# A change to a kernel

A Trainium2 kernel in raw Bass. Each change is traced through the code before it is run; then its result is given, and at the end why.

## The inputs

The reference program's inputs, by name, type and shape:

~~~text
x: float32 [3125, 32]
src: int32 [100000]
dst: int32 [100000]
edge_attr_4: float32 [100000, 4]
L0_gnn_W1: float32 [64, 64]
L0_gnn_b1: float32 [64]
L0_gnn_W2: float32 [64, 128]
L0_gnn_b2: float32 [128]
L0_gnn_W3: float32 [128, 64]
L0_gnn_b3: float32 [64]
L0_gnn_W4: float32 [64, 32]
L0_gnn_b4: float32 [32]
L2_gnn_weight: float32 [32, 32]
L2_gnn_bias: float32 [32]
L3_gnn_Wl1: float32 [32, 256]
L3_gnn_Wr1: float32 [32, 256]
L3_gnn_att1: float32 [8, 32]
L3_gnn_b1: float32 [32]
L3_gnn_g1: float32 [32]
L3_gnn_be1: float32 [32]
L3_gnn_Wl2: float32 [32, 256]
L3_gnn_Wr2: float32 [32, 256]
L3_gnn_att2: float32 [8, 32]
L3_gnn_b2: float32 [32]
L3_gnn_g2: float32 [32]
L3_gnn_be2: float32 [32]
L3_gnn_Wl3: float32 [32, 256]
L3_gnn_Wr3: float32 [32, 256]
L3_gnn_att3: float32 [8, 32]
L3_gnn_b3: float32 [32]
L3_gnn_g3: float32 [32]
L3_gnn_be3: float32 [32]
~~~

## The kernel

This version passes the check below. Parts that the changes do not touch are left out, as marked.

~~~python
from contextlib import ExitStack
import numpy as np
import concourse.bass as bass
from concourse import mybir
ALU = mybir.AluOpType
ACT = mybir.ActivationFunctionType
AX = mybir.AxisListType
F32 = mybir.dt.float32
BF16 = mybir.dt.bfloat16
I32 = mybir.dt.int32
F16 = mybir.dt.float16
P = 128
# ... lines 13 to 20 left out
SLOTS = 2 * STEPS
G = SLOTS // 8
# ... lines 23 to 26 left out
H = 8
HC = H * C
LAYERS = 3
PIECES = 16
PIECE = 4
CHUNK = PIECES * PIECE
CHUNKS = SLOTS // CHUNK
Q = SLOTS // PIECES
LAG = 10
# ... lines 36 to 46 left out
ZC = HC + H
HK = C + 1
PC = H * HK
NT = -(-(W * P) // 512)
YT = -(-2 * W // 4)
assert G % 4 == 0 and SLOTS % CHUNK == 0 and Q % 4 == 0 and G == 8 * CHUNKS
def build(nc, x, edge_blocks, L0, W_gcn, b_gcn, gat, out):
    with ExitStack() as ctx:
        def sb(name, shape, dt=F32):
            return ctx.enter_context(nc.sbuf_tensor(name, shape, dt))
        def sem(name):
            return ctx.enter_context(nc.semaphore(name))
        ps = ctx.enter_context(nc.psum_tensor("ps", [P, 8, 512], F32))
# ... lines 60 to 63 left out
        X = sb("X", [P, W, C])
# ... lines 65 to 83 left out
        xT = sb("xT", [P, 2, 512])
        ident = sb("ident", [P, P])
        identb = sb("identb", [P, P], BF16)
        iota = sb("iota", [P, P])
        ones = sb("ones", [P, P])
        w1 = sb("w1", [P, P])
        w2 = sb("w2", [P, 2, P])
        w3 = sb("w3", [P, HID])
        w4 = sb("w4", [HID, C])
        bcol = sb("bcol", [P, 2])
        b3row = sb("b3row", [P, HID])
        b4row = sb("b4row", [P, C])
        wg = sb("wg", [C, C])
        bgrow = sb("bgrow", [P, C])
        wcat = [sb(f"wcat{l}", [P, 2, ZC]) for l in range(LAYERS)]
# ... lines 99 to 105 stand in the diff
        zeros = sb("zeros", [P, P], BF16)
        lself = sb("lself", [P, W, H])
        bn = sb("bn", [P, 3, C])
        ahead = sb("ahead", [1, 2, H, PIECES + 1])
        behind = sb("behind", [1, 2, H, PIECES + 1])
        state = sb("state", [1, 2, H, PIECES + 1])
        staterow = sb("staterow", [1, 2, P])
        carrycol = sb("carrycol", [P, 2])
        anyF = sb("anyF", [P, CHUNKS])
        anyR = sb("anyR", [P, CHUNKS])
        firsts = sb("firsts", [1, 2, CHUNKS])
        first_hot = sb("first_hot", [P, CHUNKS])
        first_old = sb("first_old", [P, CHUNKS])
        lane = sb("lane", [P, 1])
# ... lines 120 to 129 left out
        powers = [nodecol[:, 2, :], nodecol[:, 4, :], nodecol[:, 2, :], nodecol[:, 7, :], nodecol[:, 2, :]] \
            + [bn[:, 1, :]] * LAYERS + [nodecol[:, 2, :]]
# ... lines 132 to 159 left out
        sltmp = xT[:, :, :].rearrange("p a b -> p (a b)")[:, 0:SLOTS]
# ... lines 161 to 178 left out
        prodself = o0[:, 0:W * HC].rearrange("p (w c) -> p w c", w=W)
# ... lines 180 to 185 left out
        rz = o2[:, 0:2048].rearrange("p (k c) -> p k c", k=4)
        xs = o2[:, 2048:2048 + 2 * CHUNK * HK].rearrange("p (a n j c) -> p a n j c", a=2, n=8, j=8)
        endmax = o0[:, 512:1024]
        ysum = o2[:, 0:W * HC].rearrange("p (w k) -> p w k", w=W)
        yself = o1[:, 0:W * HC].rearrange("p (w k) -> p w k", w=W)
        yT = o0
        XT, Z, LG, PB, AG, MISC = 0, 1, 3, 4, 5, 7
        x_in, x_zeroed, zeros_made = sem("x_in"), sem("x_zeroed"), sem("zeros_made")
        exp_asked, exp_done = sem("exp_asked"), sem("exp_done")
        weights_in, weights_zeroed = sem("weights_in"), sem("weights_zeroed")
# ... lines 196 to 203 left out
        slots_turned = sem("slots_turned")
        slots_copied = sem("slots_copied")
        flags_spread = sem("flags_spread")
        flags_turned = sem("flags_turned")
        flags_copied = sem("flags_copied")
        table_ready = sem("table_ready")
        table_stored = sem("table_stored")
        idx_made = sem("idx_made")
        gathered = [sem(f"gathered{b}") for b in range(2)]
        hot_made, hotb_made = sem("hot_made"), sem("hotb_made")
        hot_stored = [sem(f"hot_stored{b}") for b in range(2)]
        hot_in = [sem(f"hot_in{q}") for q in range(2)]
        firsts_made, firsts_spread = sem("firsts_made"), sem("firsts_spread")
# ... lines 217 to 223 stand in the diff
        weight_made, fall_made, fdiag_made = sem("weight_made"), sem("fall_made"), sem("fdiag_made")
        weight_turned, lasts_turned, endmax_copied = sem("weight_turned"), sem("lasts_turned"), sem("endmax_copied")
        fall_spread, self_added = sem("fall_spread"), sem("self_added")
        pm_made, att_summed, att_added = sem("pm_made"), sem("att_summed"), sem("att_added")
        hot_turned = sem("hot_turned")
        turned_made = sem("turned_made")
        turned_stored = [sem(f"turned_stored{b}") for b in range(2)]
        turned_in = [sem(f"turned_in{b}") for b in range(2)]
        xwin_in = [sem(f"xwin_in{b}") for b in range(2)]
        xd_summed = sem("xd_summed")
        x_turned = sem("x_turned")
        xT_copied = sem("xT_copied")
        h1_summed, h1_made = sem("h1_summed"), sem("h1_made")
# ... lines 237 to 279 left out
        n_gat = {3 + l: l for l in range(LAYERS)}
# ... lines 281 to 308 left out
        def _(pool):
# ... lines 310 to 327 left out
            for l in range(LAYERS):
# ... lines 329 to 354 left out
        def sp_attention(sp, l):
# ... lines 356 to 377 left out
            for u in range(G + LAG):
                if u + 2 < G:
                    rows_for(u + 2)
                if 0 <= u + 2 - LAG < G:
                    hot_for(u + 2 - LAG)
# ... lines 383 to 398 left out
        def _(sp):
# ... lines 400 to 406 left out
            sp.dma_start(X[:, 0:W - 1, :], x[0:(W - 1) * P, :].rearrange("(w p) c -> p w c", p=P)).then_inc(x_in, 16)
            sp.dma_start(X[0:LAST, W - 1, :], x[(W - 1) * P:N, :]).then_inc(x_in, 16)
# ... lines 409 to 419 left out
            for l in range(LAYERS):
                store_table(sp, 3 + l)
                sp_attention(sp, l)
            sp.wait_ge(table_ready, 4 + LAYERS)
            sp.dma_start(out[0:(W - 1) * P, :].rearrange("(w p) c -> p w c", p=P), X[:, 0:W - 1, :]).then_inc(out_stored, 16)
            sp.dma_start(out[(W - 1) * P:N, :], X[0:LAST, W - 1, :]).then_inc(out_stored, 16)
            sp.wait_ge(out_stored, 32)
        weights = [
            (w1[0:C, 0:HID], L0[0][C:2 * C, :]), (w1[2 * C:3 * C, HID:P], L0[0][C:2 * C, :]),
            (w1[C:2 * C, 0:HID], L0[0][0:C, :]), (w1[3 * C:4 * C, HID:P], L0[0][0:C, :]),
            (w1less[C:2 * C, :], L0[0][C:2 * C, :]), (w1less[3 * C:4 * C, :], L0[0][C:2 * C, :]),
            (w2[0:HID, 0, :], L0[2]), (w2[HID:P, 1, :], L0[2]), (w3[:, :], L0[4]), (w4[:, :], L0[6]),
# ... lines 432 to 437 left out
        for l, (Wl, Wr, att, bias, gamma, beta) in enumerate(gat):
            flat = att.rearrange("h c -> (h c)")
            weights += [(wcat[l][k * C:(k + 1) * C, k // 2, 0:HC], (Wl, Wr)[k % 2]) for k in range(4)]
            weights += [(attblk[l][hh * C:(hh + 1) * C, t, 3 * H + 4 * t + hh:3 * H + 4 * t + hh + 1],
                         att[4 * t + hh, :].rearrange("(p a) -> p a", a=1))
                        for t in range(2) for hh in range(4)]
            weights += [(wsum[l][:, 0:HC], Wr), (attrow[l][:, :], flat.partition_broadcast(P))]
# ... lines 445 to 447 left out
        def act_pass0(act):
# ... lines 449 to 454 left out
            def front2(i, b):
                act.wait_ge(x_turned, 2 * i + b + 3)
                act.activation(xT[:, b, :], ps[:, 3, :], ACT.Copy).then_inc(xT_copied, 1)
# ... lines 458 to 464 left out
            def back(i, b):
                g = 2 * i + b
                act.wait_ge(h1_summed, g + 1)
                act.activation(h1, ps[:, 4, :], ACT.Relu, bias=bcol[:, 0:1]).then_inc(h1_made, 1)
            def back2(i, b):
                g = 2 * i + b
                act.wait_ge(h2_summed, g + 1)
                act.activation(h2, ps[:, 5:7, :].rearrange("p k c -> p (k c)"), ACT.Relu, bias=bcol[:, 1:2]
# ... lines 473 to 479 left out
                    widen(*f, behind is not None)
                if ahead:
                    front(*ahead)
            pipelined_by_three(act, steps)
        def act_attention(act, l):
            def keep(g):
                act.wait_ge(gathered[g % 2], 128 * ((1 + l) * HALF + g // 2 + 1))
                act.activation(xs[:, (g // 8) % 2, g % 8, :, 0:C], rows[:, g % 2, :, 0:C], ACT.Copy).then_inc(xs_kept, 1)
            def turn(g):
                act.wait_ge(x_made, 4 * (l * G + g + 1))
                act.activation(xT[:, g % 2, :], ps[:, XT, :], ACT.Copy).then_inc(xt_ready, 1)
            def leaky(g, t):
                act.wait_ge(z_summed, 4 * (l * G + g) + 2 * t + 2)
# ... lines 493 to 499 stand in the diff
                    act.wait_ge(att_summed, 4 * (l * G + k - 1))
                to = px[k % 2].rearrange("p (a j) c -> p a j c", a=2)
                act.activation(to[:, :, :, PC:PC + H],
                               endmax.rearrange("p (j a r) -> p a j r", j=4, a=2)[:, :, :, H * n:H * n + H],
                               ACT.Copy).then_inc(pm_made, 1)
            keep(0)
            turn(0)
            for u in range(G + LAG):
                phase, done = u % 8, u // 8 - 1
                if phase == 0 and 0 <= done < CHUNKS:
                    act.wait_ge(l_summed, 4 * (l * G + 8 * done + 8))
                    act.activation(lg, ps[:, LG, :], ACT.Copy).then_inc(lg_copied, 1)
                if phase == 2 and 0 <= done < CHUNKS:
                    act.wait_ge(lasts_turned, l * CHUNKS + done + 1)
                    act.activation(endmax, ps[:, MISC, :], ACT.Copy).then_inc(endmax_copied, 1)
                    act.wait_ge(endmax_copied, l * CHUNKS + done + 1)
                    weights_of(8 * done)
                if u < G:
                    leaky(u, 0)
                k = u + 1 - LAG
                if 0 <= k < G and k % 8 != 0:
                    weights_of(k)
                if u < G:
                    leaky(u, 1)
                if phase == 1 and 0 <= done < CHUNKS:
                    act.wait_ge(d_made, l * CHUNKS + done + 1)
                    act.activation(weight, weight, ACT.Exp).then_inc(weight_made, 1)
                    act.wait_ge(e_made, l * CHUNKS + done + 1)
# ... lines 528 to 531 left out
        def act_degree(act):
            for g in range(G):
# ... lines 534 to 536 left out
                for j in range(8):
                    last_ = act.activation(srchot[:, b, j, 0:P], iota[:, :], ACT.Abs, bias=src_b[:, 8 * g + j:8 * g + j + 1])
                last_.then_inc(src_abs, 1)
                act.wait_ge(src_abs, g + 1)
                act.activation(srchot[:, b, :, 0:P], srchot[:, b, :, 0:P], ACT.Relu, bias=ones[:, 0:1], scale=-1.0
                               ).then_inc(src_hot, 1)
        def act_small(act, n, rows_, to):
            act.wait_ge(small_turned, n + 1)
            for k in range(NT):
                c = min(512, W * P - 512 * k)
                act.activation(to[0:rows_, 512 * k:512 * k + c], ps[0:rows_, k, 0:c], ACT.Copy
                               ).then_inc(small_copied, 1)
        def act_root(act, n):
            act.wait_ge(root_asked, n + 1)
# ... lines 551 to 557 stand in the diff
                act.wait_ge(flags_turned, n + 1)
                tile = (newF, newR)[n // (Q // 4)]
                k = n % (Q // 4)
                act.activation(tile[:, 4 * k:4 * k + 4, :].rearrange("p g e -> p (g e)"), ps[:, n % 8, :], ACT.Copy
                               ).then_inc(flags_copied, 1)
            act_pass0(act)
            act_small(act, 0, HID, nodeT)
            for n in range(2):
                act_root(act, n)
            act_degree(act)
            for n in range(2, 4):
                act_root(act, n)
            act_small(act, 1, C, nodeT)
            act_root(act, 4)
            for l in range(LAYERS):
# ... lines 573 to 581 left out
            act_root(act, 5 + LAYERS)
# ... lines 583 to 598 left out
        def pe_pass0(pe):
# ... lines 600 to 612 left out
            def back_a(i, b):
                g = 2 * i + b
                pe.wait_ge(xT_copied, g + 1)
                pe.matmul(ps[:, 4, :], w1[:, :], xT[:, b, :], start=True, stop=True).then_inc(h1_summed, 1)
            def back_b(i, b):
                pe.wait_ge(h1_made, 2 * i + b + 1)
                for q in range(2):
                    mm = pe.matmul(ps[:, 5 + q, :], w2[:, q, :], h1, start=True, stop=True)
# ... lines 621 to 642 left out
        def pe_convolution(pe, pas):
            base, dbase = (pas - 1) * NP, (pas - 1) * ND
            def read(i):
# ... lines 646 to 650 left out
                for j in range(2):
                    at = (2 * (i % 4) + j) * P
                    for k in range(FOLD):
                        n = len(range(k, W, FOLD)) * C
                        for s in range(3):
                            mm = pe.matmul(ps[:, GB + i % 2, 224 * j:224 * j + n], bt[b][:, k, at:at + P],
                                           tabparts[:, k::FOLD, (2 + s) * C:(3 + s) * C],
                                           start=(k == 0 and s == 0), stop=(k == FOLD - 1 and s == 2),
                                           skip_group_check=True)
# ... lines 660 to 683 left out
            def degree(g):
                pe.wait_ge(src_hot, g + 1)
                pe.wait_ge(grp_hot, g + 1)
                for j in range(8):
                    mm = pe.matmul(ps[:, DEG, 0:W], srchot[:, g % 2, j, 0:P], srchot[:, g % 2, j, P:P + W],
                                   start=False, stop=False, skip_group_check=True)
                mm.then_inc(degree_step, 1)
            pe.wait_ge(table_ready, pas + 1)
            if pas == 1:
                pe.wait_ge(zeros_made, 1)
                pe.wait_ge(grp_hot, 1)
                pe.matmul(ps[:, DEG, 0:W], zeros[:, 0:P], zeros[:, 0:W], start=True, stop=False, skip_group_check=True)
# ... lines 696 to 707 left out
            if pas == 1:
                pe.matmul(ps[:, DEG, 0:W], zeros[:, 0:P], zeros[:, 0:W], start=False, stop=True,
                          skip_group_check=True).then_inc(degree_summed, 1)
        def pe_attention(pe, l):
            def rows_in(g):
# ... lines 713 to 715 left out
                pe.wait_ge(xwin_in[b], 64 * ((l + 1) * HALF + g // 2 + 1))
                pe.wait_ge(gathered[b], 128 * ((1 + l) * HALF + g // 2 + 1))
                for j in range(4):
                    for s in range(3):
                        for side in range(2):
                            q, at = 64 * side, 4 * side + j
                            m1 = pe.matmul(ps[q:q + C, XT, j * P:(j + 1) * P],
                                           rowparts[b][:, at, 2 * C + s * C:2 * C + (s + 1) * C], identb[:, :],
                                           start=(s == 0), stop=(s == 2))
                            m2 = pe.matmul(ps[q + C:q + 2 * C, XT, j * P:(j + 1) * P],
                                           xwin[:, b, 2 * side + j // 2, s * C:(s + 1) * C],
                                           turned[:, b, at * P:(at + 1) * P], start=(s == 0), stop=(s == 2))
                            if j == 3 and s == 2:
                                m1.then_inc(x_made, 1)
# ... lines 730 to 754 stand in the diff
                    pe.wait_ge(hot_in[b], 32 * (l * HALF + k // 2 + 1))
                    pe.wait_ge(pm_made, l * G + k + 1)
                pe.wait_ge(px_made, 2 * (l * G + k) + side + 1)
                pe.wait_ge(att_added, 4 * (l * G + k) + 2 * side)
                for i in range(2):
                    for j in range(2):
                        mm = pe.matmul(ps[:, AG + i, 0:PC + H], hot[:, b, 4 * side + 2 * i + j, :],
                                       px[b][:, 4 * side + 2 * i + j, :], start=(j == 0), stop=(j == 1))
                    mm.then_inc(att_summed, 1)
            pe.wait_ge(zn_read, (l + 1) * W)
            rows_in(0)
            for u in range(G + LAG):
                phase, done, k = u % 8, u // 8 - 1, u - LAG
                at = l * CHUNKS + done
                ends = 0 <= done < CHUNKS
                if u < G:
                    z_half(u, 0)
                if 0 <= k < G:
                    sums_half(k, 0)
                if phase == 2 and ends and done > 0:
                    pe.wait_ge(fdiag_made, at + 1)
# ... lines 776 to 782 stand in the diff
                    rows_in(u + 1)
                if phase == 0 and ends:
                    pe.wait_ge(heads_made, at + 1)
                    for m, col in enumerate((upto[:, 511:512], anyF[:, done:done + 1], most_[:, 0:1],
                                             anyR[:, done:done + 1])):
                        pe.transpose(ps[0:1, MISC, m * P:(m + 1) * P], col, ident[:, :]).then_inc(tails_turned, 1)
                if phase == 1 and ends:
                    pe.wait_ge(weight_made, at + 1)
                    if at > 0:
                        pe.wait_ge(px_made, 2 * (l * G + 8 * done))
                    for m in range(4):
                        mm = pe.transpose(ps[:, PB, m * P:(m + 1) * P], weight[:, m * P:(m + 1) * P], ident[:, :])
                    mm.then_inc(weight_turned, 1)
# ... lines 796 to 820 left out
        def pe_self_sums(pe, l):
            for w in range(W):
                if w >= 8:
                    pe.wait_ge(zn_read, l * W + w - 7)
                pe.matmul(ps[:, w % 8, 0:ZC], nodeC[0:C, w * P:(w + 1) * P], wsum[l][:, :],
# ... lines 826 to 846 left out
        def _(pe):
# ... lines 848 to 878 left out
            pe.matmul(ps[:, 2, 0:2 * CHUNKS], ones[0:1, :], firsts[:, :, :].rearrange("p a b -> p (a b)"),
# ... lines 880 to 882 left out
            for l in range(LAYERS):
                pe_small(pe, 2 + l, X, C, None, nodeC)
# ... lines 885 to 889 left out
        def down(ap, k):
            return ap.unsqueeze(1).broadcast_to([ap.shape[0], k, ap.shape[1]])
        @block.vector
        def _(v):
            chain = [0]
            def link(ins):
                chain[0] += 1
                ins.then_inc(linked, 1)
                v.wait_ge(linked, chain[0])
            def tt(o, a, b, op):
                link(v.tensor_tensor(o, a, b, op))
            def ts(o, a, s1, s2, op0, op1=ALU.bypass):
                link(v.tensor_scalar(o, a, s1, s2, op0, op1))
            def stt(o, a, s_, b, op0, op1):
                link(v.scalar_tensor_tensor(o, a, s_, b, op0, op1))
            def cp(o, a):
                link(v.tensor_copy(o, a))
            asked = [0]
            def rsqrt():
# ... lines 909 to 913 left out
                link(v.reciprocal(r_, r_))
                tt(t_, x_, r_, ALU.mult)
                tt(t_, t_, r_, ALU.mult)
                ts(t_, t_, -0.5, 1.5, ALU.mult, ALU.add)
                tt(x_, r_, t_, ALU.mult)
            def layernorm(of):
                mean, var = nodecol[:, 1, :], nodecol[:, 2, :]
                link(v.tensor_reduce(mean, of, AX.X, ALU.add))
                ts(mean, mean, 1.0 / C, None, ALU.mult)
                tt(T2[:, :, :], of, wide(mean, C), ALU.subtract)
                tt(rest[:, :, :], T2[:, :, :], T2[:, :, :], ALU.mult)
                link(v.tensor_reduce(var, rest[:, :, :], AX.X, ALU.add))
                ts(var, var, 1.0 / C, EPS, ALU.mult, ALU.add)
                rsqrt()
                tt(X[:, :, :], T2[:, :, :], wide(var, C), ALU.mult)
            def give_table(of):
                hi, mid, lo = (tabparts[:, :, (2 + k) * C:(3 + k) * C] for k in range(3))
                cp(tab[:, :, 0:C], of)
                cp(hi, of)
                tt(T2[:, :, :], of, hi, ALU.subtract)
                cp(mid, T2[:, :, :])
                tt(T2[:, :, :], T2[:, :, :], mid, ALU.subtract)
                cp(lo, T2[:, :, :])
                v.sem_inc(table_ready, 1)
            def out_parts():
                return [(slice(0, 16), ps[:, 7, :].rearrange("p (w c) -> p w c", c=C)),
                        (slice(16, W), ps[:, 0, 0:(W - 16) * C].rearrange("p (w c) -> p w c", c=C))]
            def make_hot(i, b, to, made, line=iota[:, :]):
                v.tensor_tensor(to[:, b, :, :], wide(dloc[:, bass.ds(16 * i + 8 * b, 8)], P),
                                down(line, 8), ALU.is_equal).then_inc(made, 1)
            def add_steps(pas, i, b, banks, cols, between=()):
                g = pas * G + 2 * i + b
                code = v.value_load(packed[0:1, bass.ds(2 * i + b, 1)], min_val=0, max_val=(1 << 20) - 1)
                windows = [window_of(v, code, k) for k in range(4)]
                v.wait_ge(agg_summed, g + 1)
                for k, w in enumerate(windows):
                    at = acc[:, bass.ds(w, 1), 0:cols].rearrange("p a c -> p (a c)")
                    v.wait_ge(acc_added, 4 * g + k + 1)
# ... lines 952 to 958 stand in the diff
            v.memset(zeros[:, :], 0.0).then_inc(zeros_made, 1)
            v.wait_ge(edges_in, 32)
            v.wait_ge(x_zeroed, 2)
            cp(dst_all, dst_i)
            for w in range(1, W):
                link(v.tensor_scalar(junk, dst_all, float(P * w), 0.0, ALU.is_lt, ALU.add, accum_out=win[:, 0, w:w + 1]))
            v.sem_inc(counts_made, 1)
            before, blk0, blk1, steps, some = (win[:, k, :] for k in range(1, 6))
            ends, starts, shift, incr = (win[:, k, :] for k in range(6, 10))
            link(v.memset(before[:, 0:1], 0.0))
            link(v.memset(before[:, W:W + 1], float(E)))
            v.wait_ge(counts_summed, 1)
            cp(before[:, 1:W], ps[:, 0, 0:W - 1])
            cp(win_i[:, 0, :], before)
            ts(win_i[:, 0, :], win_i[:, 0, :], 8, None, ALU.arith_shift_right)
            cp(blk0, win_i[:, 0, :])
            ts(win_i[:, 1, :], before, float(BLOCK - 1), None, ALU.add)
            ts(win_i[:, 1, :], win_i[:, 1, :], 8, None, ALU.arith_shift_right)
            cp(blk1, win_i[:, 1, :])
# ... lines 978 to 981 left out
            link(v.tensor_tensor_scan(ends[:, 0:W], ones[:, 0:W], steps[:, 0:W], 0.0, ALU.mult, ALU.add))
            link(v.memset(starts[:, 0:1], 0.0))
            cp(starts[:, 1:W + 1], ends[:, 0:W])
            tt(shift, blk0, starts, ALU.subtract)
            tt(incr[:, 0:W], shift[:, 1:W + 1], shift[:, 0:W], ALU.subtract)
            link(v.memset(step_win, 0.0))
            cp(step_blk, step_no)
            for w in range(W):
                ts(step_tmp, step_no, ends[:, w:w + 1], None, ALU.is_ge)
                tt(step_win, step_win, step_tmp, ALU.add)
                stt(step_blk, step_tmp, incr[:, w:w + 1], step_blk, ALU.mult, ALU.add)
            ts(step_blk, step_blk, float(BLOCKS - 1), 0.0, ALU.min, ALU.max)
            cp(block_no[:, :], step_blk[:, STEPS:STEPS + 4])
            v.sem_inc(steps_made, 1)
            ts(step_tmp, step_win, float(W - 1), None, ALU.min)
            quad = step_tmp[0:1, 0:STEPS].rearrange("p (g k) -> p g k", k=4)
            code = win[0:1, :, :].rearrange("p a b -> p (a b)")[:, 0:G]
            stt(code, quad[:, :, 3], 32.0, quad[:, :, 2], ALU.mult, ALU.add)
            stt(code, code, 32.0, quad[:, :, 1], ALU.mult, ALU.add)
            stt(code, code, 32.0, quad[:, :, 0], ALU.mult, ALU.add)
            cp(packed[:, :], code)
            pairs = step_tmp[0:1, 0:STEPS].rearrange("p (c a n k) -> p c a n k", c=CHUNKS, a=2, n=8)
            code = code.rearrange("p (c n) -> p c n", n=8)
            stt(code, pairs[:, :, 1, :, 1], 32.0, pairs[:, :, 1, :, 0], ALU.mult, ALU.add)
            stt(code, code, 32.0, pairs[:, :, 0, :, 1], ALU.mult, ALU.add)
            stt(code, code, 32.0, pairs[:, :, 0, :, 0], ALU.mult, ALU.add)
            cp(packed2[:, :].rearrange("p (c n) -> p c n", n=8), code)
            v.wait_ge(blocks_in, 64)
            for g in range(4):
                cp(blocks_f[:, g, :], blocks_i[:, g, :])
            v.sem_inc(blocks_floated, 1)
            for g in range(4):
                ts(r_int, blocks_i[:, g, 0:BLOCK], SPAN - 1, None, ALU.bitwise_and)
                cp(r_half[:, g, :], r_int)
            v.sem_inc(r_made, 1)
            for g in range(4):
                ns = min(P, STEPS - P * g)
                for r, to in enumerate((src, dstf, prevf, nextf)):
                    v.wait_ge(slots_turned, 2 * g + r // 2 + 1)
                    for hf in range(2):
                        k = (r % 2) * 2 + hf
                        cp(to.rearrange("p (s f) -> p s f", f=2)[:, P * g:P * g + ns, hf],
                           ps[:, 2 * g + r // 2, k * P:k * P + ns])
            stt(dloc[:, :].rearrange("p (s f) -> p s f", f=2), wide(step_win[:, 0:STEPS], 2), -float(P),
                dstf.rearrange("p (s f) -> p s f", f=2), ALU.mult, ALU.add)
            ts(sltmp, dloc[:, :], 0.0, None, ALU.is_ge)
            stt(valid, dloc[:, :], float(P - 1), sltmp, ALU.is_le, ALU.mult)
            ts(gone, valid, 1.0, BIG, ALU.subtract, ALU.mult)
            tt(prevf, dstf, prevf, ALU.not_equal)
            tt(last, dstf, nextf, ALU.not_equal)
            for flag, to in ((prevf, spreads[0]), (last, spreads[1])):
                of = flag.rearrange("p (c r q) -> p c q r", c=CHUNKS, r=PIECES)
                to = to.rearrange("p (c q) r h -> p c q r h", c=CHUNKS)
                for q in range(PIECE):
                    ts(to[:, :, q, :, :], of[:, :, q, :].unsqueeze(3).broadcast_to([P, CHUNKS, PIECES, H]), -BIG, None,
                       ALU.mult)
            v.sem_inc(flags_spread, 1)
            cp(idx[:, :], src)
            v.sem_inc(idx_made, 1)
            slint = sltmp.bitcast(I32)
            cp(slint, src)
            ts(slint, slint, 7, None, ALU.arith_shift_right)
            cp(src_a, slint)
            stt(src_b, src_a, float(P), src, ALU.mult, ALU.subtract)
            tt(src_a, src_a, gone, ALU.add)
            cp(slint, src)
            ts(slint, slint, 9, None, ALU.arith_shift_right)
            cp(grp, slint)
            for k in range(FOLD):
                ts(lanes[:, k:k + 1], lane[:, 0:1], float(P * k), None, ALU.add)
            v.wait_ge(weights_in, 16 * len(weights))
            for q in (1, 3):
                at = w1[q * C:(q + 1) * C, (q // 2) * HID:(q // 2 + 1) * HID]
# ... lines 1055 to 1062 stand in the diff
            v.wait_ge(table_stored, 16)
            v.wait_ge(flags_copied, 2 * Q // 4)
            link(v.memset(acc[:, :, 0:HID + 1], 0.0))
            link(v.memset(h3[:, :, HID:HID + 1], 1.0))
            def bias0(i, b):
                g = 2 * i + b
                v.wait_ge(h3_summed, g + 1)
                v.tensor_tensor(h3[:, :, 0:HID], ps[:, 7, :].rearrange("p (j c) -> p j c", j=8),
                                down(b3row[:, :], 8), ALU.add).then_inc(h3_biased, 1)
                v.wait_ge(h3_biased, g + 1)
                v.tensor_scalar(h3[:, :, 0:HID], h3[:, :, 0:HID], 0.0, None, ALU.max).then_inc(h3_made, 1)
            def steps0(ahead, f, k, behind):
                if ahead:
                    if k:
# ... lines 1077 to 1091 left out
            cp(count, acc[:, :, HID])
            ts(most, count, 1.0, None, ALU.max)
            link(v.reciprocal(inv, most))
            cp(rs, most)
            ts(empty[:, :], count, 0.0, -BIG, ALU.is_equal, ALU.mult)
            v.wait_ge(small_summed, 1)
            tt(T1[:, :, :], wide(count, C), down(b4row[:, :], W), ALU.mult)
# ... lines 1099 to 1101 left out
            tt(T1[:, :, :], T1[:, :, :], X[:, :, :], ALU.add)
            layernorm(T1[:, :, :])
            rsqrt()
            ts(dis, count, 0.0, None, ALU.is_gt)
            tt(dis, dis, rs, ALU.mult)
            summed = acc[:, :, GROUPS * C:(GROUPS + 1) * C]
            def gcn(pas):
                base, dbase = (pas - 1) * NP, (pas - 1) * ND
                link(v.memset(acc[:, :, 0:GROUPS * C], 0.0))
                cp(ps[:, IOTA, 0:P], iota[:, :])
# ... lines 1112 to 1120 left out
                def stationary(d, k):
# ... lines 1122 to 1124 left out
                    if k == 0:
# ... lines 1126 to 1130 left out
                        link(v.tensor_tensor(gmask[:, b, :, :], wide(grp[:, 8 * g:8 * g + 8], GROUPS),
                                             down(iota[:, 0:GROUPS], 8), ALU.is_equal))
# ... lines 1133 to 1146 left out
                def plain_one_hot(p_):
# ... lines 1148 to 1150 left out
                    v.tensor_tensor(hotb[:, at % 2, :, :], wide(dloc[:, 8 * g:8 * g + 8], P), down(ps[:, IOTA, 0:P], 8),
# ... lines 1152 to 1158 left out
                def degree_groups(g):
                    if g >= 2:
                        v.wait_ge(degree_step, g - 1)
                    v.tensor_tensor(srchot[:, g % 2, :, P:P + W], wide(src_a[:, 8 * g:8 * g + 8], W),
                                    down(ps[:, IOTA, 0:W], 8), ALU.is_equal).then_inc(grp_hot, 1)
# ... lines 1164 to 1171 left out
                    if kind == "dense":
                        stationary(dbase + i // 4 + 1, i % 4)
                        pick(i)
                        if i > 0:
                            add_dense(i - 1)
                    else:
                        plain_one_hot(i + 1)
                        add_plain(i)
                    while pas == 1 and counted < G and (counted - 2) * len(ITEMS) < (n + 1) * G:
                        degree_groups(counted)
                        counted += 1
                add_dense(NS - 1)
                v.wait_ge(*order[0])
                link(v.tensor_reduce(summed, acc[:, :, 0:GROUPS * C].rearrange("p w (k c) -> p w c k", k=GROUPS), AX.X, ALU.add))
# ... lines 1186 to 1199 stand in the diff
                ts(attrow[l][:, :], attrow[l][:, :], 0.8, None, ALU.mult)
            gcn(1)
            tt(T1[:, :, :], summed, wide(dis, C), ALU.mult)
            tt(T1[:, :, :], T1[:, :, :], X[:, :, :], ALU.add)
            layernorm(T1[:, :, :])
            v.wait_ge(degree_summed, 1)
            ts(out_rs, ps[:, 7, 0:W], 1.0, None, ALU.max)
            rsqrt()
            tt(T1[:, :, :], X[:, :, :], wide(out_rs, C), ALU.mult)
            give_table(T1[:, :, :])
            v.wait_ge(flags_copied, 2 * Q // 4)
            for f, to in ((newF, anyF), (newR, anyR)):
                link(v.tensor_reduce(to[:, :], f[:, :, :].rearrange("p (c q) e -> p c (q e)", c=CHUNKS), AX.X, ALU.min))
            cp(firsts[:, 0, :], dloc[0:1, :].rearrange("p (c s) -> p c s", c=CHUNKS)[:, :, 0])
            ts(firsts[:, 1, :], newF[0:1, :, :].rearrange("p (c q) e -> p c (q e)", c=CHUNKS)[:, :, 0], -1.0, None,
# ... lines 1215 to 1217 left out
            ts(first_hot[:, :], ps[:, 2, 0:CHUNKS], lane[:, 0:1], None, ALU.is_equal)
            cp(first_old[:, :], ps[:, 2, CHUNKS:2 * CHUNKS])
            for k, t in enumerate((ahead, behind)):
                link(v.memset(t[:, :, :, :], -BIG))
            gcn(2)
            tt(T1[:, :, :], summed, wide(rs, C), ALU.mult)
            v.sem_inc(small_asked, 1)
            v.wait_ge(small_summed, 2)
            for w, o in out_parts():
                tt(T2[:, w, :], o, down(bgrow[:, :], w.stop - w.start), ALU.add)
            stt(T1[:, :, :], T2[:, :, :], 0.0, X[:, :, :], ALU.max, ALU.add)
            layernorm(T1[:, :, :])
            cp(X0[:, :, :], X[:, :, :])
            def attention(l):
# ... lines 1232 to 1237 stand in the diff
                        v.wait_ge(weight_turned, l * CHUNKS + k // 8 + 1)
                    v.wait_ge(xs_kept, l * G + k + 1)
                    to = px[k % 2][:, 4 * side:4 * side + 4, 0:PC].rearrange("p j (h k) -> p j h k", k=HK)
                    at = ps[:, PB, :].rearrange("p (j a r) -> p a j r", j=4, a=2)[:, side, :, H * n:H * n + H]
                    v.tensor_tensor(to, at.unsqueeze(3).broadcast_to([P, 4, H, HK]),
                                    xs[:, (k // 8) % 2, n, 4 * side:4 * side + 4, :].unsqueeze(2).broadcast_to([P, 4, H, HK]),
                                    ALU.mult).then_inc(px_made, 1)
                def add(k, side, windows):
                    for i in range(2):
                        m = 4 * (l * G + k) + 2 * side + i
                        at = acc[:, bass.ds(windows[2 * side + i], 1), 0:PC + H].rearrange("p a c -> p (a c)")
                        v.wait_ge(att_summed, m + 1)
                        v.wait_ge(att_added, m)
# ... lines 1251 to 1258 left out
                def exchange(c):
                    at = l * CHUNKS + c
                    v.wait_ge(tails_turned, 4 * at + 4)
                    got = ps[0:1, MISC, :].rearrange("p (s k r h) -> p s k h r", s=2, k=2, r=PIECES)
                    cp(ahead[:, :, :, 1:PIECES + 1], got[:, 0, :, :, :])
                    cp(behind[:, :, :, 0:PIECES], got[:, 1, :, :, :])
                    lines = [t.rearrange("p h r -> p (h r)") for t in (ahead[:, 0, :, :], ahead[:, 1, :, :],
                                                                       behind[:, 0, :, :], behind[:, 1, :, :],
                                                                       state[:, 0, :, :], state[:, 1, :, :])]
                    link(v.tensor_tensor_scan(lines[4], lines[1], lines[0], -BIG, ALU.add, ALU.max))
                    link(v.tensor_tensor_scan(lines[5][:, ::-1], lines[3][:, ::-1], lines[2][:, ::-1], -BIG, ALU.add, ALU.max))
                    rows_ = staterow[:, :, :].rearrange("p k (r h) -> p k h r", h=H)
                    cp(rows_[:, 0, :, :], state[:, 0, :, 0:PIECES])
                    cp(rows_[:, 1, :, :], state[:, 1, :, 1:PIECES + 1])
                    if c < CHUNKS - 1:
                        cp(ahead[:, 0, :, 0:1], state[:, 0, :, PIECES:PIECES + 1])
# ... lines 1275 to 1285 stand in the diff
                    v.scalar_tensor_tensor(lasts, newR[:, 4 * c:4 * c + 4, :].rearrange("p q e -> p (q e)"), -1.0, most_,
                                           ALU.is_lt, ALU.mult).then_inc(lasts_made, 1)
                    tt(fall[:, :], carrycol[0:H, 0:1], most_[0:H, 0:1], ALU.subtract)
                    v.tensor_scalar(fall[:, :], fall[:, :], 0.0, first_old[0:H, c:c + 1], ALU.min, ALU.mult).then_inc(e_made, 1)
                for u in range(8, G + LAG):
# ... lines 1291 to 1297 stand in the diff
                    windows = found(k) if 0 <= k < G else None
                    if phase == 2 and ends and c > 0:
                        at = acc[:, bass.ds(windows[0], 1), 0:PC].rearrange("p a (h k) -> p (a h) k", k=HK)
                        v.wait_ge(att_added, 4 * (l * G + k))
                        link(v.tensor_tensor(at, at, fscale[:, :].unsqueeze(2).broadcast_to([P, H, HK]), ALU.mult))
# ... lines 1303 to 1308 stand in the diff
                        if windows:
# ... lines 1310 to 1321 stand in the diff
                        weigh(k + 1, 0)
                        if windows:
                            add(k, 1, windows)
                        weigh(k + 1, 1)
# ... lines 1326 to 1335 stand in the diff
                give_table(X[:, :, :])
                v.sem_inc(small_asked, 1)
                for w in range(W):
                    v.wait_ge(zn_summed, l * W + w + 1)
                    stt(prodself[:, w, :], ps[:, w % 8, 0:HC], 0.0, attrow[l][:, :], ALU.max, ALU.mult)
                    v.tensor_copy(lself[:, w, :], ps[:, w % 8, HC:ZC]).then_inc(zn_read, 1)
                selfsum = selfcol[:, 0, :, :]
                v.wait_ge(table_stored, 16 * (l + 4))
                link(v.tensor_reduce(selfsum.rearrange("p w h -> p (w h)"),
                                     prodself.rearrange("p w (h c) -> p (w h) c", h=H), AX.X, ALU.add))
                v.wait_ge(zn_read, (l + 1) * W)
                tt(lself[:, :, :], lself[:, :, :], selfsum, ALU.add)
                v.sem_inc(self_added, 1)
                link(v.memset(acc[:, :, :], 0.0))
                link(v.memset(xs[:, :, :, :, C:HK], 1.0))
# ... lines 1351 to 1362 left out
                link(v.reciprocal(m, a))
                stt(s0, m, 1.0 / H, s0, ALU.mult, ALU.mult)
                stt(s1, m, 1.0 / H, s1, ALU.mult, ALU.mult)
# ... lines 1366 to 1369 left out
                tt(z4, X[:, :, :].unsqueeze(2).broadcast_to([P, W, H, C]),
# ... lines 1371 to 1374 left out
                for w, o in out_parts():
                    tt(T1[:, w, :], o, down(brow[l][:, 0, :], w.stop - w.start), ALU.add)
                if l < LAYERS - 1:
                    stt(T1[:, :, :], T1[:, :, :], 0.01, T1[:, :, :], ALU.mult, ALU.max)
                tt(T1[:, :, :], T1[:, :, :], X[:, :, :], ALU.add)
                ts(T1[:, W - 1, :], T1[:, W - 1, :], lastmask[:, 0:1], None, ALU.mult)
                link(v.tensor_reduce(bn[:, 0, :], T1[:, :, :].rearrange("p w c -> p c w"), AX.X, ALU.add))
                v.sem_inc(bn_asked, 1)
                v.wait_ge(bn_summed, 2 * l + 1)
                ts(bn[:, 0, :], ps[:, 1, 0:C], 1.0 / N, None, ALU.mult)
                tt(T2[:, :, :], T1[:, :, :], down(bn[:, 0, :], W), ALU.subtract)
                ts(T2[:, W - 1, :], T2[:, W - 1, :], lastmask[:, 0:1], None, ALU.mult)
                tt(rest[:, :, :], T2[:, :, :], T2[:, :, :], ALU.mult)
                link(v.tensor_reduce(bn[:, 0, :], rest[:, :, :].rearrange("p w c -> p c w"), AX.X, ALU.add))
                v.sem_inc(bn_asked, 1)
                v.wait_ge(bn_summed, 2 * l + 2)
                ts(bn[:, 1, :], ps[:, 2, 0:C], 1.0 / N, EPS, ALU.mult, ALU.add)
                rsqrt()
                tt(bn[:, 2, :], bn[:, 1, :], brow[l][:, 1, :], ALU.mult)
                tt(T2[:, :, :], T2[:, :, :], down(bn[:, 2, :], W), ALU.mult)
                tt(X[:, :, :], T2[:, :, :], down(brow[l][:, 2, :], W), ALU.add)
            tt(T1[:, :, :], X[:, :, :], X0[:, :, :], ALU.add)
            layernorm(T1[:, :, :])
            v.sem_inc(table_ready, 1)
def kernel(**inputs):
# ... lines 1400 to 1419 left out
    gat = [[given(f"{k}{l}", inputs[f"L3_gnn_{k}{l}"]) for k in ("Wl", "Wr", "att", "b", "g", "be")]
           for l in range(1, LAYERS + 1)]
# ... lines 1422 to 1425 left out
~~~

## The check

Each version is built for the chip and then run in the instruction-level simulator with its race detector on. The run must end, and the outputs must be finite and agree with the reference within bounds. A version can fail by a data race, a semaphore race, a deadlock, NaN or inf, wrong values, a read of memory that it has not written, or a refusal by the build. The simulator fills memory that was never written with NaN and refuses most reads of bytes that still belong to an earlier tile.

## Change 1, to the kernel above

~~~diff
--- before.py
+++ after.py
@@ -99,7 +99,6 @@
         wsum = [sb(f"wsum{l}", [C, ZC]) for l in range(LAYERS)]
         wstk = [sb(f"wstk{l}", [P, 2, C]) for l in range(LAYERS)]
         attblk = [sb(f"attblk{l}", [P, 2, 7 * H]) for l in range(LAYERS)]
-        linblk = [sb(f"linblk{l}", [P, 7 * H + P]) for l in range(LAYERS)]
         attrow = [sb(f"attrow{l}", [P, HC]) for l in range(LAYERS)]
         brow = [sb(f"brow{l}", [P, 3, C]) for l in range(LAYERS)]
         w1less = sb("w1less", [P, HID])
@@ -217,7 +216,7 @@
         att_spread = sem("att_spread")
         halves_in = [sem(f"halves_in{b}") for b in range(2)]
         x_made, xt_ready, xs_kept = sem("x_made"), sem("xt_ready"), sem("xs_kept")
-        rz_made, l_summed, lg_copied = sem("rz_made"), sem("l_summed"), sem("lg_copied")
+        rz_made, relu_made, l_summed, lg_copied = sem("rz_made"), sem("relu_made"), sem("l_summed"), sem("lg_copied")
         heads_made, tails_turned = sem("heads_made"), sem("tails_turned")
         carry_made, cols_turned = sem("carry_made"), sem("cols_turned")
         d_made, lasts_made, e_made = sem("d_made"), sem("lasts_made"), sem("e_made")
@@ -493,7 +492,7 @@
                 if l * G + g > 0:
                     act.wait_ge(l_summed, 4 * (l * G + g) + 2 * t - 2)
                 for side in range(2):
-                    act.activation(rz[:, 2 * t + side, :], ps[:, Z + side, :], ACT.Relu).then_inc(rz_made, 1)
+                    act.activation(rz[:, 2 * t + side, :], ps[:, Z + side, :], ACT.Relu, scale=0.8).then_inc(relu_made, 1)
             def weights_of(k):
                 n = k % 8
                 if k >= 2:
@@ -551,7 +550,7 @@
             act.activation(root[:, 0:powers[n].shape[1]], powers[n], ACT.Sqrt).then_inc(root_done, 1)
         @block.scalar
         def _(act):
-            act.wait_ge(weights_zeroed, 2 + 3 * LAYERS)
+            act.wait_ge(weights_zeroed, 2 + 2 * LAYERS)
             for dst, srcw in weights:
                 act.dma_start(dst, srcw).then_inc(weights_in, 16)
             for n in range(2 * Q // 4):
@@ -730,25 +729,21 @@
                                 m2.then_inc(x_made, 1)
             def z_half(g, t):
                 pe.wait_ge(xt_ready, l * G + g + 1)
-                pe.wait_ge(rz_made, 4 * (l * G + g) + 2 * t)
+                pe.wait_ge(rz_made, 2 * (l * G + g) + t)
                 for side in range(2):
                     q = 64 * side
                     pe.matmul(ps[:, Z + side, :], wcat[l][q:q + 64, side, t * P:(t + 1) * P], xT[q:q + 64, g % 2, :],
                               start=True, stop=True).then_inc(z_summed, 1)
-            def linear(g):
-                n = g % 8
-                if n == 0:
-                    pe.wait_ge(lg_copied, l * CHUNKS + g // 8)
-                pe.matmul(ps[:, LG, :], linblk[l][:, (7 - n) * H:(7 - n) * H + P], xT[:, g % 2, :],
-                          start=(n == 0), stop=False, skip_group_check=True)
             def logits_half(g, t):
                 n = g % 8
-                pe.wait_ge(rz_made, 4 * (l * G + g) + 2 * t + 2)
+                pe.wait_ge(rz_made, 2 * (l * G + g) + t + 1)
+                if n == 0 and t == 0:
+                    pe.wait_ge(lg_copied, l * CHUNKS + g // 8)
                 for side in range(2):
                     q = 64 * side + 32 * (n // 4)
                     p_ = (3 - n % 4) * H
                     pe.matmul(ps[q:q + 32, LG, :], attblk[l][:, t, p_:p_ + 4 * H], rz[:, 2 * t + side, :],
-                              start=False, stop=(n % 4 == 3 and t == 1), skip_group_check=True).then_inc(l_summed, 1)
+                              start=(n % 4 == 0 and t == 0), stop=(n % 4 == 3 and t == 1), skip_group_check=True).then_inc(l_summed, 1)
             def sums_half(k, side):
                 b = k % 2
                 if side == 0:
@@ -776,7 +771,6 @@
                     pe.wait_ge(endmax_copied, at + 1)
                     pe.matmul(ps[:, MISC, 0:H], ones[0:H, :], fdiag[:, :], start=True, stop=True).then_inc(fall_spread, 1)
                 if u < G:
-                    linear(u)
                     z_half(u, 1)
                     logits_half(u, 0)
                 if u + 1 < G:
@@ -952,7 +946,7 @@
                     v.tensor_tensor(at, at, banks[k], ALU.add).then_inc(acc_added, 1)
                     if k < len(between):
                         between[k]()
-            for t in [w1[:, :], w2[:, :, :]] + [w[:, :, :] for w in wcat] + [w[:, :, :] for w in attblk] + [w[:, :] for w in linblk]:
+            for t in [w1[:, :], w2[:, :, :]] + [w[:, :, :] for w in wcat] + [w[:, :, :] for w in attblk]:
                 v.memset(t, 0.0).then_inc(weights_zeroed, 1)
             v.memset(dst_i[:, (BLOCKS // P) * BLOCK:], NO_NODE).then_inc(x_zeroed, 1)
             v.memset(X[:, W - 1, :], 0.0).then_inc(x_zeroed, 1)
@@ -1055,8 +1049,6 @@
                 tt(at, at, w1less[q * C:(q + 1) * C, :], ALU.subtract)
             ts(lastmask[:, :], lastmask[:, :], float(LAST), None, ALU.is_lt)
             cp(identb[:, :], ident[:, :])
-            for l in range(LAYERS):
-                ts(attblk[l][:, :, 3 * H:4 * H], attblk[l][:, :, 3 * H:4 * H], 0.8, None, ALU.mult)
             v.sem_inc(weights_made, 1)
             v.wait_ge(x_in, 32)
             give_table(X[:, :, :])
@@ -1186,14 +1178,8 @@
             tt(T1[:, :, :], X[:, :, :], wide(dis, C), ALU.mult)
             give_table(T1[:, :, :])
             T2f = T2[:, :, :].rearrange("p w c -> p (w c)")
-            tmp2 = T2f[:, 0:2 * HC].rearrange("p (k c) -> p k c", k=2)
             tmp = T2f[0:C, 2 * HC:3 * HC]
             for l in range(LAYERS):
-                stt(tmp2, wcat[l][:, :, 0:HC], 0.2, down(attrow[l][:, :], 2), ALU.mult, ALU.mult)
-                for k in range(2):
-                    link(v.tensor_reduce(wcat[l][:, k, HC:ZC], tmp2[:, k, :].rearrange("p (h c) -> p h c", h=H),
-                                         AX.X, ALU.add))
-                    cp(linblk[l][:, 7 * H + 64 * k:8 * H + 64 * k], wcat[l][:, k, HC:ZC])
                 tt(wsum[l][:, 0:HC], wsum[l][:, 0:HC], wcat[l][0:C, 0, 0:HC], ALU.add)
                 stt(tmp, wsum[l][:, 0:HC], 0.2, attrow[l][0:C, :], ALU.mult, ALU.mult)
                 link(v.tensor_reduce(wsum[l][:, HC:ZC], tmp.rearrange("p (h c) -> p h c", h=H), AX.X, ALU.add))
@@ -1232,6 +1218,12 @@
                 def found(k):
                     code = v.value_load(packed2[0:1, k:k + 1], min_val=0, max_val=(1 << 20) - 1)
                     return [window_of(v, code, i) for i in range(4)]
+                def leaky(g, t):
+                    if g >= G:
+                        return
+                    v.wait_ge(relu_made, 4 * (l * G + g) + 2 * t + 2)
+                    to = rz[:, 2 * t:2 * t + 2, :]
+                    v.scalar_tensor_tensor(to, ps[:, Z:Z + 2, :], 0.2, to, ALU.mult, ALU.add).then_inc(rz_made, 1)
                 def weigh(k, side):
                     n = k % 8
                     if n == 0:
@@ -1275,11 +1267,12 @@
                     else:
                         link(v.memset(ahead[:, 0, :, 0:1], -BIG))
                     v.sem_inc(carry_made, 1)
-                def settle(c):
+                def settle(c, u):
                     at = l * CHUNKS + c
                     v.wait_ge(cols_turned, 2 * at + 2)
                     cp(carrycol[:, :], ps[:, MISC, 0:2])
                     link(scan_ahead(c, carrycol[:, 0:1]))
+                    leaky(u, 0)
                     link(scan_back(c, carrycol[:, 1:2]))
                     v.tensor_tensor(weight, lg, most_, ALU.subtract).then_inc(d_made, 1)
                     v.wait_ge(lasts_turned, at)
@@ -1291,7 +1284,7 @@
                     phase, c, k = u % 8, u // 8 - 1, u - LAG
                     ends = 0 <= c < CHUNKS
                     if phase == 1 and ends:
-                        settle(c)
+                        settle(c, u)
                     if phase == 2 and ends and c > 0:
                         v.wait_ge(fall_spread, l * (CHUNKS - 1) + c)
                         ts(fscale[:, :], ps[:, MISC, 0:H], first_hot[:, c:c + 1], 1.0, ALU.mult, ALU.add)
@@ -1303,6 +1296,7 @@
                     if phase == 0 and ends:
                         if k + 1 >= 0 and k + 1 < G:
                             weigh(k + 1, 0)
+                        leaky(u, 0)
                         v.wait_ge(lg_copied, l * CHUNKS + c + 1)
                         link(scan_ahead(c, -BIG))
                         scan_back(c, -BIG).then_inc(heads_made, 1)
@@ -1310,12 +1304,14 @@
                             add(k, 0, windows)
                         if 0 <= k + 1 < G:
                             weigh(k + 1, 1)
+                        leaky(u, 1)
                         exchange(c)
                         if windows:
                             add(k, 1, windows)
                     elif phase == 1 and ends:
                         if windows:
                             add(k, 0, windows)
+                        leaky(u, 1)
                         v.wait_ge(fall_made, l * CHUNKS + c + 1)
                         v.scalar_tensor_tensor(fdiag[:, :], ident[0:H, 0:H], fall[:, 0:1], ident[0:H, 0:H],
                                                ALU.mult, ALU.subtract).then_inc(fdiag_made, 1)
@@ -1326,10 +1322,12 @@
                     else:
                         if 0 <= k + 1 < G:
                             weigh(k + 1, 0)
+                        leaky(u, 0)
+                        if 0 <= k + 1 < G:
+                            weigh(k + 1, 1)
                         if windows:
                             add(k, 0, windows)
-                        if 0 <= k + 1 < G:
-                            weigh(k + 1, 1)
+                        leaky(u, 1)
                         if windows:
                             add(k, 1, windows)
             for l in range(LAYERS):
~~~

### Trace

1. Hunks in order.
- `linblk` leaves SBUF.
- New semaphore `relu_made`.
- Scalar `leaky` applies `scale=0.8` and now increments `relu_made`.
- The scalar wait on `weights_zeroed` falls from `2 + 3 * LAYERS` to `2 + 2 * LAYERS`.
- PE: `linear` goes. The `rz_made` thresholds halve, the `lg_copied` wait moves into `logits_half`, and its `start` becomes `n % 4 == 0 and t == 0` on bank LG=3.
- The call `linear(u)` goes.
- The vector memset list loses `linblk`.
- The 0.8 scaling of `attblk` goes.
- The `tmp2`, `wcat[:, :, HC:ZC]` and `linblk` fills go.
- A new vector `leaky(g, t)` reads banks Z and Z+1 (1 and 2), rewrites `rz`, and increments `rz_made`.
- `settle(c, u)` calls `leaky(u, 0)`.
- The `u` loop calls `leaky(u, 0)` in two of its three branches and `leaky(u, 1)` in all three, and one `weigh` moves ahead of `add`.

2. Does the `weights_zeroed` count agree? The list is now w1, w2, 3 of wcat and 3 of attblk, so 8 memsets. The wait is `2 + 2 * LAYERS` = 8. It is met exactly once all have landed.

3. Is the arithmetic the same? Before, linear terms came through `linblk` at 0.2 and a Relu through `attblk` at 0.8. Now `scale=0.8` gives 0.8·relu(z), since 0.8 is positive, and the vector adds 0.2·z with `0.2, to, ALU.mult, ALU.add`. The result is 0.2z + 0.8relu(z), which is leaky relu. `attblk` is left unscaled, which fits. `wsum` uses only `wcat[l][0:C, 0, 0:HC]`, and none of the printed uses of `wcat` needs its columns HC:ZC: `z_half` reads columns `t * P:(t + 1) * P`, up to 256. Nothing is lost here.

4. Is the new vector operand legal? `ps[:, Z:Z + 2, :]` is [P, 2, 512], and `rz[:, 2t:2t+2, :]` is [P, 2, 512] in SBUF. The Trainium skill's PSUM page allows a VectorE instruction at most one tensor input from PSUM, and there is one. Output and in1 are the same pattern in SBUF. No objection to the form.

5. Does LG accumulation still start cleanly? For chunk position n, `q = 64 * side + 32 * (n // 4)`. At n=0, t=0, quadrants 0 and 64 get `start=True`; at n=4, t=0, quadrants 32 and 96 do. Each output has 32 partitions, so by the skill's PSUM page a first matmul clears only its own quadrant of the bank. The other quadrants keep their sums. The wait `lg_copied >= l * CHUNKS + g // 8` precedes the first clear of a chunk. Sound.

6. Who increments `rz_made`, and for which g? The only printed increment is now `v.scalar_tensor_tensor(to, ps[:, Z:Z + 2, :], 0.2, to, ALU.mult, ALU.add).then_inc(rz_made, 1)` inside the vector `leaky`. The scalar engine, which formerly incremented it twice per half for every u from 0, now increments `relu_made` instead. PE asks for `2 * (l * G + g) + t + 1` from g=0 on. So the vector must call `leaky(0, 0)` first.

7. Which g does the vector call? The calls stand in `settle` and in the body of `for u in range(8, G + LAG):`. That line is old line 1290, printed in the base. It lies between the hunk ending at old 1285 and the hunk beginning at old 1291, so the change does not touch it. The first trip is u=8. Its `leaky(u, 0)` passes g=8, and no call passes u minus something. Could an unseen line call it for 0..7? `leaky` on the vector is a new name, and the left-out lines are not in the diff, so they cannot call it for this purpose. Thus g = 0 to 7 get no vector half at all.

8. The first layer by hand, l=0.
- PE: `rows_in(0)`, then u=0. `z_half(0, 0)` waits `rz_made >= 0` and passes, so `z_summed` reaches 2.
- Scalar: `leaky(0, 0)` waits `z_summed >= 2` and passes. Two Relus put `relu_made` at 2. `leaky(0, 1)` needs `z_summed >= 4`.
- PE: `z_half(0, 1)` waits `rz_made >= 2*0 + 1` = 1. Nothing has incremented it. PE stops, so `logits_half(0, 0)`, which wants 1 as well, is not reached.
- Vector: at u=8, phase=0, c=0, k=-2. `weigh` and `add` are skipped because k+1 = -1 and `windows` is None. `leaky(8, 0)` waits `relu_made >= 4*8 + 0 + 2` = 34. The value is 2.

9. Can that ring open? The vector needs 34 from the scalar engine. The scalar engine needs `z_summed` 4 from PE. PE needs `rz_made` 1 from the vector, whose queue stands at the wait for 34. No other engine increments these three in the printed code. The ring closes on every schedule.

10. Would anything halt the run earlier? The PE stream before attention is untouched. On the vector, the removed block between `give_table` and `gcn(1)` only drops writes to `T2f[:, 0:2 * HC]`, `wcat` and `linblk`; the remaining `tmp` at `2 * HC:3 * HC` is written by its own `stt` before its reduce. No printed wait counted the removed writes, since `link` keeps its own count. The self sums finish before attention on their own semaphores.

11. Does the order at phases 0 and 1 matter for later trips? At u=9, `settle(c, u)` calls `leaky(9, 0)` between the scans and `leaky(9, 1)` follows after `settle`. Each half there is called once, in order t=0 then t=1. At u=16 and above the same holds, and g ≥ G returns at once. Were the first eight groups present, the counts would run on evenly. The gap is only at the start, but nothing later is reached.

12. Is there a bank race with Z? The scalar reads of banks 1 and 2 are complete before `relu_made` rises, and the vector waits on both. PE rewrites Z only behind `rz_made`. The waits would order these accesses.

13. Weighing: the arithmetic, the PSUM flags and the zeroing count hold. The certain fault is that the vector loop begins at u=8 while PE needs `rz_made` from g=0. The first attention layer should stop with PE at `rz_made >= 1`, the scalar engine at `z_summed >= 4` and the vector at `relu_made >= 34`. A hang is forecast.

Verdict before the run: it deadlocks (chance of passing: 3 in 100).

### Result

The version deadlocked.

~~~text
DeadlockException: Deadlock detected!
simulate(): machine quiescent with 28 timeline(s) still parked — deadlock:
  core 0 I-14908: parked on SemWait { wait: SyncWait { sync_type: semaphore, id: 136, ant_name: Some("x_made"), wait_mode: sem_ge_imm, wait_value: Some(8), wait_reg: None }, receive_overhead_ns: 0 }
  core 0 I-38923: parked on SemWait { wait: SyncWait { sync_type: semaphore, id: 203, ant_name: Some("z_summed"), wait_mode: sem_ge_imm, wait_value: Some(4), wait_reg: None }, receive_overhead_ns: 8 }
  core 0 I-56827: parked on SemWait { wait: SyncWait { sync_type: semaphore, id: 139, ant_name: Some("rz_made"), wait_mode: sem_ge_imm, wait_value: Some(1), wait_reg: None }, receive_overhead_ns: 29 }
  core 0 I-5999: parked on SemWait { wait: SyncWait { sync_type: semaphore, id: 136, ant_name: Some("x_made"), wait_mode: sem_ge_imm, wait_value: Some(8), wait_reg: None }, receive_overhead_ns: 8 }
  core 0 I-97907: parked on SemWait { wait: SyncWait { sync_type: semaphore, id: 140, ant_name: Some("relu_made"), wait_mode: sem_ge_imm, wait_value: Some(34), wait_reg: None }, receive_overhead_ns: 7 }
[cut]
~~~

## Trying a fix

Steps 7 to 9 found this fault: `rz_made` 1 is PE's wait, `z_summed` 4 the scalar engine's, `relu_made` 34 the vector's; the `x_made` 8 waits need group 1, and the list is cut. The vector loop must start at `u` = 0, supplying halves for groups 0 to 7.

~~~diff
--- before.py
+++ after.py
@@ -1281,5 +1281,5 @@
                     tt(fall[:, :], carrycol[0:H, 0:1], most_[0:H, 0:1], ALU.subtract)
                     v.tensor_scalar(fall[:, :], fall[:, :], 0.0, first_old[0:H, c:c + 1], ALU.min, ALU.mult).then_inc(e_made, 1)
-                for u in range(8, G + LAG):
+                for u in range(G + LAG):
                     phase, c, k = u % 8, u // 8 - 1, u - LAG
                     ends = 0 <= c < CHUNKS
~~~

For `u` below 8, `c` is -1 and `k` is negative, so only the two `leaky` calls act, in PE's order, and `rz_made` reaches 16 before `leaky(8, 0)`. Tracing chunk ends shows the printed waits opening. The risk is a left-out PE line: if `cols_turned` comes after `z_half(u, 1)` of phase 1, `settle` would lock. The carry transposes likely come earlier, so a pass is more probable. Chance of passing: 85 in 100.

The patched version passed the check.

The run confirms that the one changed line cures the hang: the vector engine now supplies groups 0 to 7, the counts run on through the chunk ends, and the outputs agree with the reference. The patched version was not run on a chip. The patch gives up no part of the change, and the only waits it adds are those on `relu_made` inside the `leaky` calls for groups 0 to 7. The forecast's order for the carry transposes was a guess at left-out lines; the passing run rules out the lock it feared.

## Why change 1 failed

A wait for a count not yet reached opens only if work already issued, or some engine that can still advance, raises the count. Before the change the scalar engine raised `rz_made` for every `u` from 0, so the vector loop could start at 8: it had no chunk end to settle and no sums to add before then. A chip running these waits would hang too (not run); the Trainium skill's hang page names unsatisfiable semaphore waits as a cause.

The trace in hindsight. Steps 7 to 9 decided it, and they hold. Step 7 set the left-out lines aside because the diff adds no calls there, and the ring in the message bears that out. The deadlock settles the doubt about an earlier halt in step 10, since the run reached attention. The later groups and sums that steps 5, 11 and 12 speak of were not reached in that run; the patched version passed the check with those lines, which supports them in the simulator only.

To carry over. When a change moves a semaphore's increment to another engine, run that engine's loop from its first trip and check that its range covers every index the waiting engine counts from, above all where the old loop started late because it had no early work.
